# A change to a kernel

A Trainium2 kernel in Tile. Each change is traced through the code before it is run; then its result is given, and at the end why.

## The inputs

From the reference program:

~~~python
kernel_name = 'mk_decoder_preln_d1_seqx_r4_195fe3'
~~~

The reference program's inputs, by name, type and shape:

~~~text
x: float32 [16, 128, 1024]
ctx_4096: float32 [16, 128, 1024]
L0_attn_Wq: float32 [1024, 1024]
L0_attn_Wk: float32 [1024, 256]
L0_attn_Wv: float32 [1024, 256]
L0_attn_Wo: float32 [1024, 1024]
L0_ffn_W_res: float32 [16, 1024]
L0_ffn_W_pre: float32 [4, 1024]
L0_ffn_W_post: float32 [4, 1024]
L0_ffn_H_res_base: float32 [4, 4]
L0_ffn_H_pre_base: float32 [4]
L0_ffn_H_post_base: float32 [4]
L0_ffn_gate: float32 [1]
L0_ffn_W_branch: float32 [256, 256]
~~~

## The kernel

This version passes the check below.

~~~python
import heapq
import math
from contextlib import ExitStack
import numpy as np
import concourse.bass as bass
import concourse.tile as tile
from concourse import mybir
from concourse._compat import with_exitstack
FP = mybir.dt.float32
FR = mybir.dt.float32r
BF = mybir.dt.bfloat16
AF = mybir.ActivationFunctionType
ALU = mybir.AluOpType
AX = mybir.AxisListType
PSUM = bass.MemoryType.PSUM
DRAM = bass.MemoryType.DRAM
B, L, D = 16, 128, 1024
NK = D // 128
HD, NH, NKV = 32, 32, 8
TG = 4
W = TG * 128
NQKV = D + 2 * NKV * HD
ENDS = [7, 13, 16]
TOPK = 9
ITERS = 50
REFRESH = 7
TAU = 0.1
LN_EPS = 1e-5
RMS_EPS = 1.1920929e-07
PERIOD = 33
T_S, T_MX, T_M, T_ST, T_PT, T_SUM, T_DIV, T_OUT = 0, 3.29, 13.22, 1.0, 2.56, 54.8, 422239.83, 5.08
T_LN, T_X, T_DEL, T_TOP, T_WT, T_X2, T_DLD = 7.24, 5, 0, 9.35, 3.53, 2.3, 1.0
T_Z, T_ZT, T_LT, T_LOG, T_XP, T_XPT = 15, 2.82, 0.76, 8.03, 14.22, 1.18
SKS, MIXS = [45.0, 257.52, 400.81, 8, 8, 8], [11.22, 56.61, 24.78, 4, 4, 4]
NB = dict(mz=2, mx=1, hm=1, z=1, pt=4, xt=3, sv=2, s=2, P=2, qn=1, kept=2, corr=2, wT=2, ch=2, c=3, R=2)
HEAD = [[], [0], [1], [1, 0]]
SPEC = [[0, 0, 0, 0], [1, 1, 1, 1], [1, 1, 1, 1], [1, 1, 1, 1]]
BATCHES = 16
NF, SQ = 2, 0
XPA, YA = 0, 2
NEWT = 1
ACC, RSA = 1, 0
T_FILL, T_SPEC = 39.7, 24.48
REUSE, LNA = 'tile', 11
SKPS = [3, 0, 0, 0, 0, 0]
BIG = 3.0e38
NEG = -1.0e30
FIRST = ["ident", "cos", "sin", "f_c", "f_u"]
SECOND = ["mask", "f_k", "f_w", "g", "ge", "go", "sel"]
def constant_matrices():
    m = {}
    inv = (1.0 / np.float32(500000.0) ** (np.arange(0, HD, 2, dtype=np.float32) / np.float32(HD))).astype(np.float32)
    freqs = (np.arange(L, dtype=np.float32)[:, None] * inv[None]).astype(np.float32)
    m["cos"] = np.repeat(np.cos(freqs).T, 8, 0)
    m["sin"] = np.repeat(np.sin(freqs).T, 8, 0)
    p = np.arange(128)
    m["mask"] = np.where(p[None] > p[:, None], NEG, 0.0)
    m["ident"] = np.eye(128)
    t, f = np.arange(128)[:, None], np.arange(64)[None]
    sign = (-1.0) ** t
    even = 2 * np.pi * ((t * f) % 128) / 128
    odd = 2 * np.pi * ((t * (2 * f + 1)) % 256) / 256
    im = -np.sin(even)
    im[:, :1] = sign
    m["f_k"] = np.concatenate([np.cos(even), im], 1)
    m["f_c"] = m["f_k"].copy()
    m["f_c"][127, 0] += 128
    m["f_w"] = np.concatenate([np.cos(odd), -np.sin(odd)], 1)
    m["f_u"] = m["f_w"].copy()
    m["f_u"][127] -= m["f_w"].sum(0)
    g = np.concatenate([np.cos(even), -np.sin(even)], 1).T * 2 / 128
    g[0], g[64] = 0, sign[:, 0] / 128
    m["g"] = g
    ge = np.concatenate([np.cos(even), np.sin(even)], 1).T / 128
    ge[0], ge[64] = 1 / 256, sign[:, 0] / 256
    m["ge"] = ge
    m["go"] = np.concatenate([np.cos(odd), np.sin(odd)], 1).T / 128
    m["sel"] = (p[:, None] % 32 == p[None]) * 1.0
    return np.ascontiguousarray(np.stack([m[k] for k in FIRST + SECOND], 1).astype(np.float32))
def constant_tokens():
    return np.repeat(np.eye(32, dtype=np.float32), 4, 0)
@with_exitstack
def tile_decoder(ctx: ExitStack, tc, x, cx, wqkv, wo, wlog, base, gate, wb, mats, toks, zero, eye4, out):
    nc = tc.nc
    ACT, DVE, POOL, PE, SP = nc.scalar, nc.vector, nc.gpsimd, nc.tensor, nc.sync
    ACT.preload_act_table_set("natural_log_exp_and_others")
    SPQ = (SP, ACT)[SQ]
    cpool = ctx.enter_context(tc.tile_pool(name="const", bufs=1))
    small = ctx.enter_context(tc.tile_pool(name="small", bufs=3))
    dram = ctx.enter_context(tc.tile_pool(name="dram", bufs=1, space=DRAM))
    ident = cpool.tile([128, 128], FP, name="ident")
    qd = [dram.tile([TG, 2, 4, 2, 128, 128], FP, name=f"qd{g}") for g in range(B // TG)]
    kd = [dram.tile([TG, 2, 2, 128, 128], FP, name=f"kd{g}") for g in range(B // TG)]
    vd = [dram.tile([128, 256], FP, name=f"vd{b}") for b in range(B)]
    sd = dram.tile([B, 2, 2, 128, D], FP, name="sd")
    def rsqrt(v, eps):
        ve = small.tile([128, 1], FP, name="ve")
        DVE.tensor_scalar_add(ve, v, eps)
        r = small.tile([128, 1], FP, name="r")
        ACT.activation(r, ve, AF.Ln)
        r0 = small.tile([128, 1], FP, name="r0")
        ACT.activation(r0, r, AF.Exp, scale=-0.5)
        h = small.tile([128, 1], FP, name="h")
        DVE.tensor_scalar(h, r0, ve, r0, ALU.mult, ALU.mult)
        DVE.tensor_scalar(h, h, -0.5, 1.5, ALU.mult, ALU.add)
        r1 = small.tile([128, 1], FP, name="r1")
        DVE.tensor_scalar_mul(r1, r0, h)
        return r1
    def layernorm(o, i):
        st = small.tile([128, 2, 6], FP, name="st")
        for n in range(2):
            DVE.bn_stats(st[:, n, :], i[:, n * 512 : (n + 1) * 512])
        mv = small.tile([128, 2], FP, name="mv")
        DVE.bn_aggr(mv, st)
        r = rsqrt(mv[:, 1:2], LN_EPS)
        DVE.tensor_scalar(o, i, mv[:, 0:1], r, ALU.subtract, ALU.mult)
        return mv[:, 1:2], r
    def layernorm_act(o, i, sums, norm):
        mean = small.tile([128, 1], FP, name="mean")
        DVE.tensor_scalar(mean, sums[:, 0:1], sums[:, 1:2], -1.0 / D, ALU.add, ALU.mult)
        var = small.tile([128, 1], FP, name="var")
        ACT.activation(o, i, AF.Square, bias=mean, accum_out=var)
        DVE.tensor_scalar_mul(var, var, 1.0 / D)
        r = rsqrt(var, LN_EPS)
        if norm:
            DVE.tensor_scalar_mul(mean, mean, r)
            ACT.activation(o, i, AF.Identity, bias=mean, scale=r)
        else:
            DVE.tensor_scalar(o, i, mean, r, ALU.add, ALU.mult)
        return var, r
    def over(a, n):
        return a.unsqueeze(2).to_broadcast([128, a.shape[1], n])
    def repeat(a, n):
        return a.unsqueeze(1).to_broadcast([128, n, a.shape[1]])
    context = ExitStack()
    p2 = context.enter_context(tc.tile_pool(name="att2", bufs=2, side="right"))
    ps_f = ctx.enter_context(tc.tile_pool(name="ps_f", bufs=3, space=PSUM))
    with ExitStack() as att:
        xp = att.enter_context(tc.tile_pool(name="xs", bufs=2))
        wp = att.enter_context(tc.tile_pool(name="w", bufs=1))
        ps_mm = att.enter_context(tc.tile_pool(name="ps_mm", bufs=5, space=PSUM))
        am = p2.tile([128, len(FIRST) - 1, 128], FP, name="am", bufs=1)
        A = {k: am[:, i, :] for i, k in enumerate(FIRST[1:])}
        wh = wp.tile([128, NK, NQKV], FR, name="wh")
        wl = wp.tile([128, NK, NQKV], FR, name="wl")
        nc.scalar.dma_start(out=ident, in_=mats[:, 0, :])
        nc.scalar.dma_start(out=am, in_=mats[:, 1 : len(FIRST), :])
        def weights(j, n):
            k, c = slice(n * 4, n * 4 + 4), slice(j * 256, (j + 1) * 256)
            raw = p2.tile([128, 4, 256], FP, name="raw", padded_shape=[128, 4, 256])
            (SP, nc.scalar)[n].dma_start(out=raw, in_=wqkv[j, n])
            ACT.copy(wh[:, k, c], raw)
            (DVE, POOL)[n].tensor_sub(wl[:, k, c], raw, wh[:, k, c].bitcast(FP))
        def transposed(b, xh, xl):
            xt = p2.tile([128, D], FP, name="xt")
            SP.dma_start(out=xt, in_=x[b])
            layernorm(xt, xt)
            at = slice(b % TG * 128, (b % TG + 1) * 128)
            for h in range(2):
                tp = ps_f.tile([128, 4, 128], FP, name="ps")
                for k in range(4):
                    PE.transpose(tp[:, k, :], xt[:, (4 * h + k) * 128 : (4 * h + k + 1) * 128], ident)
                ACT.copy(xh[h][:, :, at], tp)
                DVE.tensor_sub(xl[h][:, :, at], tp, xh[h][:, :, at].bitcast(FP))
        def spectra(b):
            cb = p2.tile([128, D], FP, name="raw")
            SP.dma_start(out=cb, in_=cx[b])
            for i, m in enumerate(("f_c", "f_u")):
                re, im = sd[b, i, 0], sd[b, i, 1]
                F = p2.tile([128, D], FP, name="F", bufs=NF)
                for n in range(2):
                    cols = slice(n * 512, (n + 1) * 512)
                    ps = ps_f.tile([128, 512], FP, name="ps")
                    PE.matmul(ps, lhsT=A[m], rhs=cb[:, cols], start=True, stop=True)
                    ACT.copy(F[:, cols], ps)
                SPQ.dma_start(out=re[0:64, :], in_=F[0:64, :])
                o = 1 - i
                if o:
                    SPQ.dma_start(out=re[64:65, :], in_=F[64:65, :])
                SPQ.dma_start(out=re[64 + o : 128, :], in_=F[o:64, :])
                for h in range(2):
                    SPQ.dma_start(out=im[64 * h + o : 64 * h + 64, :], in_=F[64 + o : 128, :])
        four = lambda a: a.rearrange("p (t l) -> p t l", t=TG)
        def rotated(xh, xl, col, d):
            xs = []
            for u in range(2):
                ps = ps_mm.tile([128, W], FP, name="mm")
                c = slice(col + u * 128, col + (u + 1) * 128)
                for k in range(NK):
                    h, r = xh[k // 4][:, k % 4, :], xl[k // 4][:, k % 4, :]
                    PE.matmul(ps, lhsT=wh[:, k, c], rhs=h, start=k == 0, stop=False)
                    PE.matmul(ps, lhsT=wh[:, k, c], rhs=r, start=False, stop=False)
                    PE.matmul(ps, lhsT=wl[:, k, c], rhs=h, start=False, stop=k == NK - 1)
                xs.append(ps)
            co, si = repeat(A["cos"], TG), repeat(A["sin"], TG)
            for u in range(2):
                a = p2.tile([128, W], FP, name="ra")
                DVE.tensor_mul(four(a), four(xs[0]), (co, si)[u])
                b = p2.tile([128, W], FP, name="rb")
                DVE.tensor_mul(four(b), four(xs[1]), (si, co)[u])
                POOL.tensor_tensor(a, a, b, (ALU.subtract, ALU.add)[u])
                hi = p2.tile([128, W], FR, name="hi")
                ACT.copy(hi, a)
                lo = p2.tile([128, W], FR, name="lo")
                POOL.tensor_sub(lo, a, hi.bitcast(FP))
                for i, o in enumerate((hi, lo)):
                    SP.dma_start(out=d[:, i, u].rearrange("b c t -> c b t"), in_=four(o.bitcast(FP)))
        def values(g, xh, xl):
            for t in range(TG):
                ps = ps_mm.tile([128, 256], FP, name="mm", padded_shape=[128, W])
                at = slice(t * 128, (t + 1) * 128)
                for k in range(NK):
                    h, r = xh[k // 4][:, k % 4, at], xl[k // 4][:, k % 4, at]
                    vh, vl = wh[:, k, D + 256 :], wl[:, k, D + 256 :]
                    PE.matmul(ps, lhsT=h, rhs=vh, start=k == 0, stop=False)
                    PE.matmul(ps, lhsT=r, rhs=vh, start=False, stop=False)
                    PE.matmul(ps, lhsT=h, rhs=vl, start=False, stop=k == NK - 1)
                v = p2.tile([128, 256], FP, name="v", bufs=1)
                ACT.copy(v, ps)
                SP.dma_start(out=vd[g * TG + t], in_=v)
        def tokens(g):
            xh = [xp.tile([128, 4, W], FR, name=f"xh{h}") for h in range(2)]
            xl = [xp.tile([128, 4, W], FR, name=f"xl{h}") for h in range(2)]
            for t in range(TG):
                transposed(g * TG + t, xh, xl)
                yield xh, xl
        done = [0]
        def more_spectra(n):
            for _ in range(n):
                if done[0] < B:
                    spectra(done[0])
                    done[0] += 1
        blocks = iter([(j, n) for j in (4, 5, 0, 1, 2, 3) for n in range(2)])
        def more_weights(n):
            for _ in range(n):
                if (j := next(blocks, None)) is not None:
                    weights(*j)
        SP.dma_start(out=sd[:, 0, 1, 0:128:64, :], in_=zero)
        for t, ahead in enumerate(tokens(0)):
            for what in HEAD[t]:
                (more_weights if what else more_spectra)(1)
        for g in range(B // TG):
            xh, xl = ahead
            coming = iter(tokens(g + 1) if g + 1 < B // TG else ())
            more_weights(2)
            rotated(xh, xl, D, kd[g])
            more_weights(2)
            values(g, xh, xl)
            for p in range(4):
                more_weights(2)
                rotated(xh, xl, p * 256, qd[g][:, :, p])
                more_spectra(SPEC[g][p])
                ahead = next(coming, None)
    wp = ctx.enter_context(tc.tile_pool(name="wo", bufs=1, reuse_waits=REUSE))
    q1 = ctx.enter_context(tc.tile_pool(name="seq1", bufs=1, reuse_waits=REUSE))
    q2 = ctx.enter_context(tc.tile_pool(name="seq2", bufs=2, reuse_waits=REUSE))
    q3 = ctx.enter_context(tc.tile_pool(name="seq3", bufs=3, reuse_waits=REUSE))
    late = []
    def q_late():
        if not late:
            more_spectra(B)
            context.close()
            late.append(ctx.enter_context(tc.tile_pool(name="late", bufs=1, side="right", reuse_waits=REUSE)))
        return late[0]
    sk = ctx.enter_context(tc.tile_pool(name="sink", bufs=1, reuse_waits=REUSE))
    ps_sc = ctx.enter_context(tc.tile_pool(name="ps_sc", bufs=2, space=PSUM, reuse_waits=REUSE))
    ps_av = ctx.enter_context(tc.tile_pool(name="ps_av", bufs=1, space=PSUM, reuse_waits=REUSE))
    ps_o = ctx.enter_context(tc.tile_pool(name="ps_o", bufs=1, space=PSUM, reuse_waits=REUSE))
    bm = wp.tile([128, len(SECOND), 128], FP, name="bm")
    M = {k: bm[:, i, :] for i, k in enumerate(SECOND)}
    base_sb = wp.tile([128, 24], FP, name="base_sb")
    gate_sb = wp.tile([128, 1], FP, name="gate_sb")
    toks_sb = wp.tile([128, 32], FP, name="toks_sb")
    eye_sb = wp.tile([128, 16], FP, name="eye_sb")
    wlog_sb = wp.tile([128, NK, 32], FP, name="wlog_sb")
    wb_sb = wp.tile([128, 2, 256], FP, name="wb_sb")
    woh = wp.tile([128, NK, D], FR, name="woh")
    wol = wp.tile([128, NK, D], FR, name="wol")
    identb = wp.tile([128, 128], BF, name="identb")
    maskb = wp.tile([128, 128], BF, name="maskb")
    ones = wp.tile([128, 32], FP, name="ones")
    KS = [wp.tile([98, NKV * 128], FR, name=f"ks{i}") for i in range(2)]
    SP.dma_start(out=bm, in_=mats[:, len(FIRST) :, :])
    nc.scalar.dma_start(out=base_sb, in_=base.partition_broadcast(128))
    nc.scalar.dma_start(out=gate_sb, in_=gate.partition_broadcast(128))
    nc.scalar.dma_start(out=toks_sb, in_=toks)
    nc.scalar.dma_start(out=eye_sb, in_=eye4.partition_broadcast(128))
    nc.scalar.dma_start(out=wlog_sb, in_=wlog.rearrange("(k p) n -> p k n", p=128))
    nc.scalar.dma_start(out=wb_sb, in_=wb.rearrange("(k p) n -> p k n", p=128))
    DVE.tensor_copy(identb, ident)
    DVE.tensor_copy(maskb, M["mask"])
    POOL.memset(ones, 1.0)
    NINTH = [wp.tile([128, 4, 8], FP, name=f"ninth{i}") for i in range(3)]
    for i in range(3):
        POOL.memset(NINTH[i], -BIG)
    turn = [0]
    two = wp.tile([128, 1], FP, name="two")
    POOL.memset(two, 2.0)
    for i in range(2):
        POOL.memset(KS[i][96:98, :].bitcast(FP), 1.0)
    def weights_out(c):
        raw = q2.tile([128, D], FP, name="sv", bufs=NB["sv"], padded_shape=[128, D])
        SP.dma_start(out=raw, in_=wo[c * 128 : (c + 1) * 128, :])
        ACT.copy(woh[:, c, :], raw)
        (DVE, POOL)[c % 2].tensor_sub(wol[:, c, :], raw, woh[:, c, :].bitcast(FP))
    sg = wp.tile([128, 1], FP, name="sg")
    DVE.tensor_scalar(sg, gate_sb, -1.0, 87.0, ALU.mult, ALU.min)
    ACT.activation(sg, sg, AF.Exp)
    DVE.tensor_scalar_add(sg, sg, 1.0)
    sig = wp.tile([128, 1], FP, name="sig")
    DVE.reciprocal(sig, sg)
    rest = wp.tile([128, 1], FP, name="rest")
    DVE.tensor_scalar(rest, sig, -1.0, 1.0, ALU.mult, ALU.add)
    diag = wp.tile([128, 16], FP, name="diag")
    DVE.tensor_scalar_mul(diag, eye_sb, rest)
    scale = 1.0 / math.sqrt(HD)
    max_d = [[dram.tile([2, 16, 128], FP, name=f"mx{b}_{f}") for f in range(2)] for b in range(B)]
    def keys(b):
        g, t = divmod(b, TG)
        ks = KS[b % 2]
        rows = kd[g][t].rearrange("i u (d h) t -> i (u d) (h t)", h=8)
        for r, i in enumerate((0, 1, 0)):
            SP.dma_start(out=ks[32 * r : 32 * r + 32, :].bitcast(FP), in_=rows[i])
        return ks
    def queries(b, f):
        g, t = divmod(b, TG)
        qs = q2.tile([98, 2, 1024], FR, name="qs")
        rows = qd[g][t, :, 2 * f : 2 * f + 2].rearrange("i p u (d h) t -> i (u d) p (h t)", h=8)
        for r, i in enumerate((0, 0, 1)):
            SP.dma_start(out=qs[32 * r : 32 * r + 32].bitcast(FP), in_=rows[i])
        return qs.rearrange("r p c -> r (p c)")
    def maxima(b, ks, qs, f):
        mx = small.tile([128, 16], FP, name="mx")
        for s in range(4):
            g = 4 * f + s
            sc = ps_sc.tile([128, 4, 128], FP, name="sc")
            PE.matmul(sc, lhsT=identb, rhs=repeat(maskb, 4), start=True, stop=False)
            for j in range(4):
                h = 4 * s + j
                PE.matmul(
                    sc[:, j, :],
                    lhsT=qs[0:96, h * 128 : (h + 1) * 128],
                    rhs=ks[0:96, g * 128 : (g + 1) * 128],
                    start=False,
                    stop=j == 3,
                )
            DVE.tensor_reduce(mx[:, 4 * s : 4 * s + 4], sc, AX.X, ALU.max)
            yield T_S
        yield T_MX
        tp = ps_sc.tile([16, 128], FP, name="sc", padded_shape=[128, 512])
        PE.transpose(tp, mx, ident)
        nh = q2.tile([16, 128], FR, name="nh")
        ACT.activation(nh, tp, AF.Copy, scale=-1.0)
        nl = q2.tile([16, 128], FR, name="nl")
        DVE.scalar_tensor_tensor(nl, tp, -1.0, nh.bitcast(FP), ALU.mult, ALU.subtract)
        for i, o in enumerate((nh, nl)):
            SP.dma_start(out=max_d[b][f][i], in_=o.bitcast(FP))
        SP.dma_start(out=qs[96:98, :].bitcast(FP), in_=max_d[b][f].rearrange("i h t -> i (h t)"))
    def attended(b, ks, qs, v, f):
        pts = []
        for s in range(4):
            g = 4 * f + s
            st = ps_sc.tile([128, 512], FP, name="sc")
            PE.matmul(
                st, lhsT=ks[:, g * 128 : (g + 1) * 128], rhs=qs[:, s * 512 : (s + 1) * 512], start=True, stop=True
            )
            pt = q3.tile([128, 4, 128], FP, name="pt", bufs=NB["pt"])
            ACT.activation(pt.rearrange("p j t -> p (j t)"), st, AF.Exp, scale=scale)
            POOL.affine_select(
                pt, pt, pattern=[[0, 4], [1, 128]], compare_op=ALU.is_ge, fill=0.0, base=0, channel_multiplier=-1
            )
            pts.append(pt)
            yield T_ST
        yield T_PT
        sm = ps_av.tile([128, 512], FP, name="sm")
        for s, pt in enumerate(pts):
            PE.matmul(sm[32 * s : 32 * s + 32, :], lhsT=ones, rhs=pt, start=True, stop=True)
        av = ps_av.tile([128, 512], FP, name="av")
        for s, pt in enumerate(pts):
            n = (4 * f + s) * HD
            PE.matmul(av[32 * s : 32 * s + 32, :], lhsT=v[:, n : n + HD], rhs=pt, start=True, stop=True)
        R = q2.tile([128, 512], FP, name="R", bufs=NB["R"])
        ACT.activation(R, sm, AF.Ln)
        ACT.activation(R, R, AF.Exp, scale=-1.0)
        c = q2.tile([128, 512], FP, name="c", bufs=NB["c"])
        if NEWT == 0:
            DVE.tensor_mul(c, R, av)
        elif NEWT == 1:
            DVE.scalar_tensor_tensor(c, R, -1.0, sm, ALU.mult, ALU.mult)
            DVE.scalar_tensor_tensor(R, c, 2.0, R, ALU.add, ALU.mult)
            DVE.tensor_mul(c, R, av)
        elif NEWT == 3:
            e = q2.tile([128, 512], FP, name="e", bufs=1)
            DVE.tensor_mul(e, R, sm)
            DVE.tensor_mul(c, R, av)
            DVE.scalar_tensor_tensor(c, e, -2.0, c, ALU.add, ALU.mult)
        else:
            e = q2.tile([128, 512], FP, name="e", bufs=1)
            DVE.tensor_mul(e, R, sm)
            DVE.tensor_mul(c, R, av)
            if NEWT == 2:
                ACT.activation(e, e, AF.Identity, bias=two, scale=-1.0)
            else:
                POOL.tensor_scalar(e, e, -1.0, 2.0, ALU.mult, ALU.add)
            POOL.tensor_mul(c, c, e)
        ch = q2.tile([128, 512], FR, name="ch", bufs=NB["ch"])
        ACT.copy(ch, c)
        cl = q2.tile([128, 512], FR, name="cl", bufs=NB["ch"])
        POOL.tensor_sub(cl, c, ch.bitcast(FP))
        return ch, cl
    def added(xt, n, ps, sums, sign=1.0):
        o = xt[:, n * 512 : (n + 1) * 512]
        DVE.scalar_tensor_tensor(o, ps, sign, o, ALU.mult, ALU.add, accum_out=sums[:, n : n + 1])
    def projected_out(xt, cs, n, sums):
        cols = slice(n * 512, (n + 1) * 512)
        ps = ps_o.tile([128, 512], FP, name="o")
        for k in range(NK):
            h, r = (a[:, (k % 4) * 128 : (k % 4 + 1) * 128] for a in cs[k // 4])
            PE.matmul(ps, lhsT=h, rhs=woh[:, k, cols], start=k == 0, stop=False)
            PE.matmul(ps, lhsT=r, rhs=woh[:, k, cols], start=False, stop=False)
            PE.matmul(ps, lhsT=h, rhs=wol[:, k, cols], start=False, stop=k == NK - 1)
        added(xt, n, ps, sums, -1.0 if NEWT == 3 else 1.0)
    def cross(b, i, of, m, cols):
        ps = ps_f.tile([128, 512], FP, name="ps")
        PE.matmul(ps, lhsT=M[m], rhs=of, start=True, stop=True)
        v = q2.tile([128, 2, 512], FP, name="sv", bufs=NB["sv"], padded_shape=[128, 2, 512])
        SP.dma_start(out=v, in_=sd[b, i, :, :, cols].rearrange("r p c -> p r c"))
        s = q_late().tile([128, 512], FP, name="s", bufs=NB["s"])
        ACT.copy(s[0:64, :], ps[64:128, :])
        ACT.activation(s[64:128, :], ps[0:64, :], AF.Copy, scale=-1.0)
        P = q_late().tile([128, 512], FP, name="P", bufs=NB["P"])
        DVE.tensor_mul(P, v[:, 0, :], ps)
        POOL.tensor_mul(s, s, v[:, 1, :])
        POOL.tensor_add(P, P, s)
        return P
    def delays(b, qn, cols):
        P = cross(b, 0, qn[:, cols], "f_k", cols)
        yield T_X
        cps = ps_f.tile([128, 4, 128], FP, name="ps")
        for i in range(4):
            PE.matmul(cps[:, i, :], lhsT=P[:, i * 128 : (i + 1) * 128], rhs=M["g"], start=True, stop=True)
        corr = q2.tile([128, 4, 128], FP, name="corr", bufs=NB["corr"])
        ACT.copy(corr, cps)
        top = small.tile([128, 4, 8], FP, name="top")
        kept = q2.tile([128, 4, 128], FP, name="kept", bufs=NB["kept"])
        for i in range(4):
            DVE.max(top[:, i, :], corr[:, i, :])
            DVE.match_replace(kept[:, i, :], top[:, i, :], corr[:, i, :], -BIG)
        ninth = NINTH[turn[0] % len(NINTH)]
        turn[0] += 1
        DVE.tensor_reduce(ninth[:, :, 0], kept, AX.X, ALU.max)
        neg = small.tile([128, 4], FP, name="neg")
        POOL.tensor_scalar_mul(neg, top[:, :, 0], -1.0)
        ex = small.tile([128, 4, TOPK], FP, name="ex")
        DVE.tensor_sub(ex[:, :, 0:8], top, top[:, :, 0:1].to_broadcast([128, 4, 8]))
        DVE.tensor_sub(ex[:, :, 8], ninth[:, :, 0], top[:, :, 0])
        ACT.activation(ex, ex, AF.Exp)
        rs = small.tile([128, 4], FP, name="rs")
        DVE.tensor_reduce(rs, ex, AX.X, ALU.add)
        DVE.reciprocal(rs, rs)
        for i in range(4):
            DVE.match_replace(kept[:, i, :], ninth[:, i, :], kept[:, i, :], -BIG)
            ACT.activation(corr[:, i, :], corr[:, i, :], AF.Exp, bias=neg[:, i : i + 1])
            if RSA:
                ACT.activation(corr[:, i, :], corr[:, i, :], AF.Copy, scale=rs[:, i : i + 1])
        if not RSA:
            POOL.tensor_mul(corr, corr, over(rs, 128))
        DVE.scalar_tensor_tensor(kept, kept, -BIG, corr, ALU.is_equal, ALU.mult)
        return kept
    def delayed(b, xt, cols, kept, sums):
        tp = ps_f.tile([128, 4, 128], FP, name="ps")
        for i in range(4):
            PE.transpose(tp[:, i, :], kept[:, i, :], ident)
        wT = q_late().tile([128, 512], FP, name="wT", bufs=NB["wT"])
        ACT.copy(wT, tp.rearrange("p i l -> p (i l)"))
        yield T_WT
        pe = cross(b, 0, wT, "f_k", cols)
        yield T_X2
        po = cross(b, 1, wT, "f_w", cols)
        yield T_X
        o = ps_f.tile([128, 512], FP, name="ps")
        PE.matmul(o, lhsT=M["ge"], rhs=pe, start=True, stop=False)
        PE.matmul(o, lhsT=M["go"], rhs=po, start=False, stop=True)
        added(xt, cols.start // 512, o, sums)
    xd = [dram.tile([128, D], FP, name=f"xd{b}") for b in range(B)]
    zd = [dram.tile([128, D], FP, name=f"zd{b}") for b in range(B)]
    hd = [dram.tile([128, 4, 4], FP, name=f"hd{b}") for b in range(B)]
    def logits(b, xt, lg, sums):
        if YA == 2:
            SP.dma_start(out=out[b], in_=xt)
        z = q_late().tile([128, D], FP, name="z", bufs=NB["z"])
        var, r = layernorm_act(z, xt, sums, LNA & 8) if LNA & 2 else layernorm(z, xt)
        SP.dma_start(out=zd[b], in_=z)
        ms = small.tile([128, 1], FP, name="ms")
        DVE.tensor_scalar(ms, r, var, r, ALU.mult, ALU.mult)
        r = rsqrt(ms, RMS_EPS)
        yield T_Z
        zT = q_late().tile([128, NK, 128], FP, name="zT")
        for h in range(2):
            tp = ps_f.tile([128, 4, 128], FP, name="ps")
            for k in range(4):
                PE.transpose(tp[:, k, :], z[:, (4 * h + k) * 128 : (4 * h + k + 1) * 128], ident)
            ACT.copy(zT[:, 4 * h : 4 * h + 4, :], tp)
        yield T_ZT
        ps = ps_f.tile([128, 128], FP, name="ps", padded_shape=[128, 512])
        for k in range(NK):
            s = slice(32 * (k % 4), 32 * (k % 4) + 32)
            PE.matmul(ps[s, :], lhsT=wlog_sb[:, k, :], rhs=zT[:, k, :], start=k < 4, stop=k >= 4)
        lT = q1.tile([128, 128], FP, name="lT")
        ACT.copy(lT, ps)
        yield T_LT
        ps = ps_f.tile([128, 24], FP, name="ps", padded_shape=[128, 512])
        PE.matmul(ps, lhsT=lT, rhs=M["sel"][:, 0:24], start=True, stop=True)
        DVE.scalar_tensor_tensor(lg, ps, r, base_sb, ALU.mult, ALU.add)
        return z
    def branch(b, xt, z, lg):
        hp = small.tile([128, 2, 4], FP, name="hp")
        l4 = lg[:, 16:24].rearrange("p (k n) -> p k n", k=2)
        mx = small.tile([128, 2], FP, name="mx2")
        DVE.tensor_reduce(mx, l4, AX.X, ALU.max)
        DVE.tensor_sub(hp, l4, mx.unsqueeze(2).to_broadcast([128, 2, 4]))
        ACT.activation(hp, hp, AF.Exp)
        DVE.tensor_reduce(mx, hp, AX.X, ALU.add)
        rx = small.tile([128, 2], FP, name="rx")
        DVE.reciprocal(rx, mx)
        DVE.tensor_mul(hp, hp, rx.unsqueeze(2).to_broadcast([128, 2, 4]))
        xp = q_late().tile([128, 256], FP, name="xp")
        if XPA:
            xs = q_late().tile([128, 2, 256], FP, name="xs")
            ACT.activation(xp, z[:, 0:256], AF.Copy, scale=hp[:, 0, 0:1])
            for n in range(1, 4):
                o = xs[:, n % 2, :]
                ACT.activation(o, z[:, n * 256 : (n + 1) * 256], AF.Copy, scale=hp[:, 0, n : n + 1])
                POOL.tensor_add(xp, xp, o)
        else:
            DVE.tensor_scalar_mul(xp, z[:, 0:256], hp[:, 0, 0:1])
            for n in range(1, 4):
                DVE.scalar_tensor_tensor(xp, z[:, n * 256 : (n + 1) * 256], hp[:, 0, n : n + 1], xp, ALU.mult, ALU.add)
        yield T_XP
        tp = ps_f.tile([128, 2, 128], FP, name="ps", padded_shape=[128, 4, 128])
        for k in range(2):
            PE.transpose(tp[:, k, :], xp[:, k * 128 : (k + 1) * 128], ident)
        xpT = q_late().tile([128, 2, 128], FP, name="xpT")
        ACT.copy(xpT, tp)
        yield T_XPT
        ps = ps_f.tile([128, 256], FP, name="ps", padded_shape=[128, 512])
        for k in range(2):
            PE.matmul(ps, lhsT=xpT[:, k, :], rhs=wb_sb[:, k, :], start=k == 0, stop=k == 1)
        if YA:
            ys = q_late().tile([128, 4, 256], FP, name="mx", bufs=NB["mx"])
            for i in range(4):
                ACT.activation(ys[:, i, :], ps, AF.Copy, scale=hp[:, 1, i : i + 1])
            if YA == 2:
                POOL.dma_start(out=out[b], in_=ys.rearrange("p i c -> p (i c)"), accum_op=ALU.add)
                return
            POOL.tensor_add(xt, xt, ys.rearrange("p i c -> p (i c)"))
        else:
            for i in range(4):
                o = xt[:, i * 256 : (i + 1) * 256]
                DVE.scalar_tensor_tensor(o, ps, hp[:, 1, i : i + 1], o, ALU.mult, ALU.add)
        SP.dma_start(out=out[b] if ACC else xd[b], in_=xt)
    def sinkhorn(Z, n, gi):
        flat = lambda a: a.rearrange("p t i j -> p (t i) j")
        turned = lambda a: a.rearrange("p t i j -> p t j i")
        of_cols = lambda a: a.unsqueeze(2).to_broadcast([128, n, 4, 4])
        uv = sk.tile([128, 2, n, 4], FP, name=f"uv{gi % 2}")
        un, vn = uv[:, 0], uv[:, 1]
        P = sk.tile([128, n, 4, 4], FP, name=f"P{gi % 2}")
        for rows in (True, False):
            m = sk.tile([128, n, 4], FP, name=f"m{gi % 2}")
            m_over = over(m.rearrange("p t i -> p (t i)"), 4)
            l = sk.tile([128, n, 4], FP, name=f"l{gi % 2}")
            if rows:
                DVE.tensor_reduce(m, Z, AX.X, ALU.max)
                DVE.tensor_sub(flat(P), flat(Z), m_over)
            else:
                DVE.tensor_sub(flat(P), flat(Z), over(un.rearrange("p t i -> p (t i)"), 4))
                DVE.tensor_reduce(m, turned(P), AX.X, ALU.max)
                DVE.tensor_sub(P, P, of_cols(m))
            ACT.activation(P, P, AF.Exp)
            DVE.tensor_reduce(l, P if rows else turned(P), AX.X, ALU.add)
            ACT.activation(l, l, AF.Ln)
            DVE.tensor_add(un if rows else vn, m, l)
        assert (ITERS - 1) % REFRESH == 0
        for block in range((ITERS - 1) // REFRESH):
            DVE.tensor_sub(flat(P), flat(Z), over(un.rearrange("p t i -> p (t i)"), 4))
            DVE.tensor_sub(P, P, of_cols(vn))
            ACT.activation(P, P, AF.Exp)
            prod = sk.tile([128, 2, n, 4], FP, name=f"prod{gi % 2}", bufs=2)
            for it in range(REFRESH):
                s = sk.tile([128, 2, n, 4], FP, name=f"s{gi % 2}", bufs=2)
                r = sk.tile([128, 2, n, 4], FP, name=f"r{gi % 2}", bufs=2)
                DVE.tensor_reduce(s[:, 0], P, AX.X, ALU.add)
                DVE.reciprocal(r[:, 0], s[:, 0])
                (POOL if SKPS[gi] & 1 else DVE).tensor_mul(flat(P), flat(P), over(r[:, 0].rearrange("p t i -> p (t i)"), 4))
                DVE.tensor_reduce(s[:, 1], turned(P), AX.X, ALU.add)
                DVE.reciprocal(r[:, 1], s[:, 1])
                (POOL if SKPS[gi] & 2 else DVE).tensor_mul(P, P, of_cols(r[:, 1]))
                if it == 0:
                    POOL.tensor_copy(prod, s)
                else:
                    POOL.tensor_mul(prod, prod, s)
            if block < (ITERS - 1) // REFRESH - 1:
                ACT.activation(prod, prod, AF.Ln)
                DVE.tensor_add(uv, uv, prod)
            yield SKS[gi]
        return P
    def mixed(bs, lg):
        n, gi = len(bs), ENDS.index(bs[-1] + 1)
        Z = sk.tile([128, n, 4, 4], FP, name=f"Z{gi % 2}")
        DVE.tensor_scalar_mul(Z.rearrange("p t i j -> p t (i j)"), lg[:, :, 0:16], 1.0 / TAU)
        H = (yield from sinkhorn(Z, n, gi)).rearrange("p t i j -> p t (i j)")
        DVE.scalar_tensor_tensor(H, H, sig, repeat(diag, n), ALU.mult, ALU.add)
        HT = sk.tile([128, n, 4, 4], FP, name=f"HT{gi % 2}")
        POOL.tensor_copy(HT, H.rearrange("p t (i j) -> p t j i", i=4))
        for t, b in enumerate(bs):
            SP.dma_start(out=hd[b], in_=HT[:, t])
        yield 4
        for t, b in enumerate(bs):
            hs = small.tile([128, 4, 4], FP, name="hs")
            SP.dma_start(out=hs, in_=hd[b].rearrange("(k t) j i -> (t j) k i", k=4))
            z = q_late().tile([128, 4, 256], FP, name="mz", bufs=NB["mz"])
            SP.dma_start(out=z, in_=zd[b].rearrange("(k t) (j c) -> (t j) k c", k=4, j=4))
            xt = q_late().tile([128, 4, 256], FP, name="mx", bufs=NB["mx"])
            if not ACC:
                SP.dma_start(out=xt, in_=xd[b].rearrange("(k t) (j c) -> (t j) k c", k=4, j=4))
            hm = q_late().tile([128, 4, 32, 4], FP, name="hm", bufs=NB["hm"])
            POOL.tensor_mul(
                hm,
                hs.unsqueeze(2).to_broadcast([128, 4, 32, 4]),
                toks_sb.unsqueeze(1).unsqueeze(3).to_broadcast([128, 4, 32, 4]),
            )
            for h in range(2):
                ps = ps_f.tile([128, 2, 256], FP, name="ps")
                for k in range(2):
                    PE.matmul(
                        ps[:, k, :],
                        lhsT=hm[:, 2 * h + k].rearrange("p t i -> p (t i)"),
                        rhs=z[:, 2 * h + k, :],
                        start=True,
                        stop=True,
                    )
                if ACC:
                    ACT.copy(xt[:, 2 * h : 2 * h + 2, :], ps)
                else:
                    DVE.tensor_add(xt[:, 2 * h : 2 * h + 2, :], xt[:, 2 * h : 2 * h + 2, :], ps)
            o = out[b].rearrange("(k t) (j c) -> (t j) k c", k=4, j=4)
            if ACC:
                POOL.dma_start(out=o, in_=xt, accum_op=ALU.add)
            else:
                SP.dma_start(out=o, in_=xt)
            yield MIXS[gi]
    groups = [list(range(a, e)) for a, e in zip([0, *ENDS], ENDS)]
    cols = [slice(0, 512), slice(512, 1024)]
    lgs = {}
    def batch(b):
        if b == 0:
            for c in range(NK):
                weights_out(c)
        ks = keys(b)
        QS = []
        for f in range(2):
            QS.append(queries(b, f))
            yield from maxima(b, ks, QS[f], f)
        v = q2.tile([128, 256], FP, name="v")
        SP.dma_start(out=v, in_=vd[b])
        yield T_M
        cs = []
        for f in range(2):
            cs.append((yield from attended(b, ks, QS[f], v, f)))
        yield T_SUM
        xt = q_late().tile([128, D], FP, name="xt", bufs=NB["xt"])
        SP.dma_start(out=xt, in_=x[b])
        sums = small.tile([128, 2], FP, name="sums", bufs=8)
        for n in range(2):
            projected_out(xt, cs, n, sums)
            yield T_OUT
        qn = q_late().tile([128, D], FP, name="qn", bufs=NB["qn"])
        layernorm_act(qn, xt, sums, LNA & 4) if LNA & 1 else layernorm(qn, xt)
        yield T_LN
        kept = []
        for c in cols:
            kept.append((yield from delays(b, qn, c)))
            yield T_DEL
        yield T_TOP
        sums = small.tile([128, 2], FP, name="sums", bufs=8)
        for c, k in zip(cols, kept):
            yield from delayed(b, xt, c, k, sums)
        yield T_DLD
        bs = next(bs for bs in groups if b in bs)
        if b == bs[0]:
            lgs[bs[0]] = sk.tile([128, len(bs), 24], FP, name="lg", bufs=2)
        lg = lgs[bs[0]][:, b - bs[0], :]
        z = yield from logits(b, xt, lg, sums)
        yield T_LOG
        yield from branch(b, xt, z, lg)
        if b == bs[-1]:
            yield 0.0
            yield from mixed(bs, lgs[bs[0]])
    def fill():
        while done[0] < B and not late:
            more_spectra(1)
            yield T_SPEC
    flows = [(b * PERIOD, b, batch(b)) for b in range(BATCHES)] + [(T_FILL, B, fill())]
    heapq.heapify(flows)
    while flows:
        t, b, flow = heapq.heappop(flows)
        if (wait := next(flow, None)) is not None:
            heapq.heappush(flows, (t + wait, b, flow))
    if not late:
        more_spectra(B)
        context.close()
_OUT = ((B, L, D), np.float32)
def kernel(**inputs):
    import concourse.bacc as bacc
    from concourse.bass_utils import run_bass_kernel_spmd
    a = {k: np.asarray(v) for k, v in inputs.items()}
    wq = a["L0_attn_Wq"].reshape(D, 4, 8, 2, HD // 2).transpose(0, 1, 3, 4, 2).reshape(D, D)
    wk = a["L0_attn_Wk"].reshape(D, 8, 2, HD // 2).transpose(0, 2, 3, 1).reshape(D, 256)
    wo = a["L0_attn_Wo"].reshape(2, 4, 4, HD, D).transpose(0, 2, 1, 3, 4).reshape(D, D)
    wlog = np.concatenate([a["L0_ffn_W_res"], a["L0_ffn_W_pre"], a["L0_ffn_W_post"], np.zeros((8, D), np.float32)]).T
    base = np.concatenate(
        [a["L0_ffn_H_res_base"].reshape(-1), a["L0_ffn_H_pre_base"], a["L0_ffn_H_post_base"]]
    )
    given = {
        "x": a["x"],
        "cx": a["ctx_4096"],
        "wqkv": np.concatenate([wq, wk, a["L0_attn_Wv"]], 1).reshape(2, 4, 128, 6, 256).transpose(3, 0, 2, 1, 4),
        "wo": wo,
        "wlog": wlog,
        "base": base,
        "gate": a["L0_ffn_gate"],
        "wb": a["L0_ffn_W_branch"],
        "mats": constant_matrices(),
        "toks": constant_tokens(),
        "zero": np.zeros((B, 2, D), np.float32),
        "eye4": np.eye(4, dtype=np.float32).reshape(16),
    }
    nc = bacc.Bacc("TRN2", target_bir_lowering=False, num_devices=1)
    arrays, args = {}, []
    for name, v in given.items():
        v = np.ascontiguousarray(v)
        arrays[f"in_{name}"] = v
        args.append(nc.dram_tensor(f"in_{name}", v.shape, mybir.dt.from_np(v.dtype), kind="ExternalInput").ap())
    shape, dtype = _OUT
    args.append(nc.dram_tensor("out_0", shape, mybir.dt.from_np(np.dtype(dtype)), kind="ExternalOutput").ap())
    with tile.TileContext(nc, schedule_with_timeline_sim=True) as tc:
        tile_decoder(tc, *args)
    r = run_bass_kernel_spmd(nc, [arrays], core_ids=[0])
    return r.results[0]["out_0"]
~~~

## The check

Each version is built for the chip and then run in the instruction-level simulator with its race detector on. The run must end, and the outputs must be finite and agree with the reference within bounds. A version can fail by a data race, a semaphore race, a deadlock, NaN or inf, wrong values, a read of memory that it has not written, or a refusal by the build. The simulator fills memory that was never written with NaN and refuses most reads of bytes that still belong to an earlier tile. Tile gives a tile its slot at its first write; tiles of one tag take their slots in the order in which the code first writes them, while other ready work may be reordered; a deadlock over slots is found when the kernel is built.

## Change 1, to the kernel above

~~~diff
--- before.py
+++ after.py
@@ -28,17 +28,16 @@
 LN_EPS = 1e-5
 RMS_EPS = 1.1920929e-07
 PERIOD = 33
-T_S, T_MX, T_M, T_ST, T_PT, T_SUM, T_DIV, T_OUT = 0, 3.29, 13.22, 1.0, 2.56, 54.8, 422239.83, 5.08
+T_S, T_MX, T_M, T_ST, T_PT, T_SUM, T_DIV, T_OUT = 0, 3.29, 13.22, 1.0, 2.56, 46.8, 8.0, 5.08
 T_LN, T_X, T_DEL, T_TOP, T_WT, T_X2, T_DLD = 7.24, 5, 0, 9.35, 3.53, 2.3, 1.0
 T_Z, T_ZT, T_LT, T_LOG, T_XP, T_XPT = 15, 2.82, 0.76, 8.03, 14.22, 1.18
 SKS, MIXS = [45.0, 257.52, 400.81, 8, 8, 8], [11.22, 56.61, 24.78, 4, 4, 4]
-NB = dict(mz=2, mx=1, hm=1, z=1, pt=4, xt=3, sv=2, s=2, P=2, qn=1, kept=2, corr=2, wT=2, ch=2, c=3, R=2)
+NB = dict(mz=2, mx=1, hm=1, z=1, pt=4, xt=3, sv=2, s=2, P=2, qn=1, kept=2, corr=2, wT=2, ch=2, c=2, R=2)
 HEAD = [[], [0], [1], [1, 0]]
 SPEC = [[0, 0, 0, 0], [1, 1, 1, 1], [1, 1, 1, 1], [1, 1, 1, 1]]
 BATCHES = 16
 NF, SQ = 2, 0
 XPA, YA = 0, 2
-NEWT = 1
 ACC, RSA = 1, 0
 T_FILL, T_SPEC = 39.7, 24.48
 REUSE, LNA = 'tile', 11
@@ -101,10 +100,10 @@
         r0 = small.tile([128, 1], FP, name="r0")
         ACT.activation(r0, r, AF.Exp, scale=-0.5)
         h = small.tile([128, 1], FP, name="h")
-        DVE.tensor_scalar(h, r0, ve, r0, ALU.mult, ALU.mult)
+        DVE.scalar_tensor_tensor(h, r0, ve, r0, ALU.mult, ALU.mult)
         DVE.tensor_scalar(h, h, -0.5, 1.5, ALU.mult, ALU.add)
         r1 = small.tile([128, 1], FP, name="r1")
-        DVE.tensor_scalar_mul(r1, r0, h)
+        DVE.tensor_mul(r1, r0, h)
         return r1
     def layernorm(o, i):
         st = small.tile([128, 2, 6], FP, name="st")
@@ -123,7 +122,7 @@
         DVE.tensor_scalar_mul(var, var, 1.0 / D)
         r = rsqrt(var, LN_EPS)
         if norm:
-            DVE.tensor_scalar_mul(mean, mean, r)
+            DVE.tensor_mul(mean, mean, r)
             ACT.activation(o, i, AF.Identity, bias=mean, scale=r)
         else:
             DVE.tensor_scalar(o, i, mean, r, ALU.add, ALU.mult)
@@ -294,8 +293,6 @@
     for i in range(3):
         POOL.memset(NINTH[i], -BIG)
     turn = [0]
-    two = wp.tile([128, 1], FP, name="two")
-    POOL.memset(two, 2.0)
     for i in range(2):
         POOL.memset(KS[i][96:98, :].bitcast(FP), 1.0)
     def weights_out(c):
@@ -314,6 +311,9 @@
     diag = wp.tile([128, 16], FP, name="diag")
     DVE.tensor_scalar_mul(diag, eye_sb, rest)
     scale = 1.0 / math.sqrt(HD)
+    sum_d, inv_d = (
+        [[dram.tile([4, 512], FP, name=f"{k}{b}_{f}") for f in range(2)] for b in range(B)] for k in ("sum", "inv")
+    )
     max_d = [[dram.tile([2, 16, 128], FP, name=f"mx{b}_{f}") for f in range(2)] for b in range(B)]
     def keys(b):
         g, t = divmod(b, TG)
@@ -356,7 +356,7 @@
         for i, o in enumerate((nh, nl)):
             SP.dma_start(out=max_d[b][f][i], in_=o.bitcast(FP))
         SP.dma_start(out=qs[96:98, :].bitcast(FP), in_=max_d[b][f].rearrange("i h t -> i (h t)"))
-    def attended(b, ks, qs, v, f):
+    def attended(b, ks, qs, v, f, todo, cs):
         pts = []
         for s in range(4):
             g = 4 * f + s
@@ -372,45 +372,38 @@
             pts.append(pt)
             yield T_ST
         yield T_PT
+        if f:
+            cs.append(divided(*todo.pop()))
         sm = ps_av.tile([128, 512], FP, name="sm")
         for s, pt in enumerate(pts):
             PE.matmul(sm[32 * s : 32 * s + 32, :], lhsT=ones, rhs=pt, start=True, stop=True)
+        sums = q2.tile([128, 512], FP, name="sums", bufs=1)
+        ACT.copy(sums, sm)
+        SP.dma_start(out=sum_d[b][f], in_=sums[0:128:32, :])
+        few = small.tile([128, 16], FP, name="few")
+        SP.dma_start(out=few, in_=sum_d[b][f].rearrange("s (p c) -> (s p) c", c=16))
         av = ps_av.tile([128, 512], FP, name="av")
         for s, pt in enumerate(pts):
             n = (4 * f + s) * HD
             PE.matmul(av[32 * s : 32 * s + 32, :], lhsT=v[:, n : n + HD], rhs=pt, start=True, stop=True)
+        inv = small.tile([128, 16], FP, name="inv")
+        DVE.reciprocal(inv, few)
+        SP.dma_start(out=inv_d[b][f].rearrange("s (p c) -> (s p) c", c=16), in_=inv)
         R = q2.tile([128, 512], FP, name="R", bufs=NB["R"])
-        ACT.activation(R, sm, AF.Ln)
-        ACT.activation(R, R, AF.Exp, scale=-1.0)
+        for s in range(4):
+            SP.dma_start(out=R[32 * s : 32 * s + 32, :], in_=inv_d[b][f][s].partition_broadcast(32))
+        todo.append((R, av))
+    def divided(R, av):
         c = q2.tile([128, 512], FP, name="c", bufs=NB["c"])
-        if NEWT == 0:
-            DVE.tensor_mul(c, R, av)
-        elif NEWT == 1:
-            DVE.scalar_tensor_tensor(c, R, -1.0, sm, ALU.mult, ALU.mult)
-            DVE.scalar_tensor_tensor(R, c, 2.0, R, ALU.add, ALU.mult)
-            DVE.tensor_mul(c, R, av)
-        elif NEWT == 3:
-            e = q2.tile([128, 512], FP, name="e", bufs=1)
-            DVE.tensor_mul(e, R, sm)
-            DVE.tensor_mul(c, R, av)
-            DVE.scalar_tensor_tensor(c, e, -2.0, c, ALU.add, ALU.mult)
-        else:
-            e = q2.tile([128, 512], FP, name="e", bufs=1)
-            DVE.tensor_mul(e, R, sm)
-            DVE.tensor_mul(c, R, av)
-            if NEWT == 2:
-                ACT.activation(e, e, AF.Identity, bias=two, scale=-1.0)
-            else:
-                POOL.tensor_scalar(e, e, -1.0, 2.0, ALU.mult, ALU.add)
-            POOL.tensor_mul(c, c, e)
+        DVE.tensor_mul(c, R, av)
         ch = q2.tile([128, 512], FR, name="ch", bufs=NB["ch"])
         ACT.copy(ch, c)
         cl = q2.tile([128, 512], FR, name="cl", bufs=NB["ch"])
         POOL.tensor_sub(cl, c, ch.bitcast(FP))
         return ch, cl
-    def added(xt, n, ps, sums, sign=1.0):
+    def added(xt, n, ps, sums):
         o = xt[:, n * 512 : (n + 1) * 512]
-        DVE.scalar_tensor_tensor(o, ps, sign, o, ALU.mult, ALU.add, accum_out=sums[:, n : n + 1])
+        DVE.scalar_tensor_tensor(o, ps, 1.0, o, ALU.mult, ALU.add, accum_out=sums[:, n : n + 1])
     def projected_out(xt, cs, n, sums):
         cols = slice(n * 512, (n + 1) * 512)
         ps = ps_o.tile([128, 512], FP, name="o")
@@ -419,7 +412,7 @@
             PE.matmul(ps, lhsT=h, rhs=woh[:, k, cols], start=k == 0, stop=False)
             PE.matmul(ps, lhsT=r, rhs=woh[:, k, cols], start=False, stop=False)
             PE.matmul(ps, lhsT=h, rhs=wol[:, k, cols], start=False, stop=k == NK - 1)
-        added(xt, n, ps, sums, -1.0 if NEWT == 3 else 1.0)
+        added(xt, n, ps, sums)
     def cross(b, i, of, m, cols):
         ps = ps_f.tile([128, 512], FP, name="ps")
         PE.matmul(ps, lhsT=M[m], rhs=of, start=True, stop=True)
@@ -492,7 +485,7 @@
         var, r = layernorm_act(z, xt, sums, LNA & 8) if LNA & 2 else layernorm(z, xt)
         SP.dma_start(out=zd[b], in_=z)
         ms = small.tile([128, 1], FP, name="ms")
-        DVE.tensor_scalar(ms, r, var, r, ALU.mult, ALU.mult)
+        DVE.scalar_tensor_tensor(ms, r, var, r, ALU.mult, ALU.mult)
         r = rsqrt(ms, RMS_EPS)
         yield T_Z
         zT = q_late().tile([128, NK, 128], FP, name="zT")
@@ -665,9 +658,11 @@
         v = q2.tile([128, 256], FP, name="v")
         SP.dma_start(out=v, in_=vd[b])
         yield T_M
-        cs = []
+        cs, todo = [], []
         for f in range(2):
-            cs.append((yield from attended(b, ks, QS[f], v, f)))
+            yield from attended(b, ks, QS[f], v, f, todo, cs)
+        yield T_DIV
+        cs.append(divided(*todo.pop()))
         yield T_SUM
         xt = q_late().tile([128, D], FP, name="xt", bufs=NB["xt"])
         SP.dma_start(out=xt, in_=x[b])
~~~

### Trace

1. The diff in order.
 - Constants: T_SUM goes from 54.8 to 46.8, T_DIV becomes 8.0, NB `c` goes from 3 to 2, and NEWT goes.
 - `rsqrt`, `layernorm_act`, `logits`: [128,1] products change from `tensor_scalar` forms to `scalar_tensor_tensor` or `tensor_mul`.
 - Tile `two` is removed.
 - New DRAM tiles `sum{b}_{f}` and `inv{b}_{f}` of [4,512].
 - `attended` gains `todo, cs`, a q2 tag `sums` (bufs 1), and small tags `few` and `inv` ([128,16], bufs 3). R is filled by four DMAs instead of Ln/Exp.
 - `divided` is split out; tags c, ch, cl move into it.
 - `added` loses `sign`.
 - `batch` yields T_DIV and then calls `divided` for f=1.

2. Are the small products still the same numbers? `DVE.scalar_tensor_tensor(h, r0, ve, r0, ALU.mult, ALU.mult)` follows the operand order out, in0, scalar, in1 seen in `added`, so h = (r0*ve)*r0. `ms` is (r*var)*r. `tensor_mul(r1, r0, h)` and the in-place `tensor_mul(mean, mean, r)` multiply equal [128,1] shapes. Both SBUF inputs start at partition 0, so the Trainium skill's hang rule for two inputs in different quadrants does not apply.

3. Are removed names still read? `two` was read only under NEWT == 2, which is gone. `sign` was passed only by `projected_out`, now `added(xt, n, ps, sums)`. `divided` is defined after `attended` but before any `batch` generator runs. The generator expression unpacks exactly two lists, for "sum" and "inv", with distinct names.

4. Data path of the denominator. `PE.matmul(sm[32 * s : 32 * s + 32, :], lhsT=ones, rhs=pt...)` leaves 32 equal rows for each s. `ACT.copy(sums, sm)` moves all 128 rows to SBUF, so no DMA touches PSUM. `sums[0:128:32, :]` selects partitions 0, 32, 64, 96: four rows, matching [4,512]. The partition step is in dim 0, the dimension from which a DMA takes partitions.

5. Reshape: `"s (p c) -> (s p) c", c=16` gives p=32 and 128 rows of 16. Row 32s+p holds sum s, columns 16p to 16p+15. For s=0, p=0 it is columns 0..15 of the first row; for s=3, p=31 it is columns 496..511 of the last. `inv` is written through the same view, so inv_d[s] is the reciprocal of row s. `R[32*s : 32*s+32]` takes `inv_d[b][f][s].partition_broadcast(32)`, [32,512], for s=0..3, covering all 128 partitions. R, few and inv are each fully written before they are read.

6. Can the DRAM round trip race? The skill's DMA page says two DMAs on one queue are not ordered in completion. Here `sum_d` and `inv_d` are tiles of the `dram` pool, so the write to `sum_d[b][f]` and the read into `few` form a tracked RAW pair, as do the `inv` store and the four R loads. The passing `max_d` path uses this shape of access. Each (b,f) has its own DRAM tile, so there is no reuse hazard.

7. Does the av bank (bufs=1) outlive its slot? Times for batch b start at 33b. The two `maxima` take 2×3.29 = 6.58; T_M brings 19.80; `attended` f=0 takes 4×1.0+2.56 and writes av at 26.36. For f=1, at 32.92, `cs.append(divided(*todo.pop()))` comes before the new sm and av. The last `divided` is at 40.92. Batch b+1 first writes av at 59.36. Thus every av is read before the next av is written in code order. The same intervals hold for a middle batch and for b=15. R (bufs 2) follows the same order, and q2 `sums` (bufs 1) is drained by its DMA each time.

8. Can c with two buffers deadlock with ch? ch and cl (2 each) of batch b are held until `projected_out`, at 40.92+46.8 = 87.72 and 92.80, the same times as before since 32.92+54.8 = 87.72. Batch b+1 asks for ch at 65.92 and 73.92, so those copies wait while c(b+1,0) and c(b+1,1) occupy both c slots. The next c is b+2's at 98.92, after both projections of b in code. The projections of b read only ch/cl of b, woh, wol and xt, none of which needs c or ch of b+1. They free both ch slots, then the c slots drain. No cycle closes; meanwhile both multiplications of b+1 can already have released av.

9. PSUM banks: ps_f 3, ps_sc 2, sm and av 2, ps_o 1, total 8 as before. sm is read only by one ACT copy; DVE multiplies R from SBUF with av from PSUM, a single PSUM tensor input.

10. Space, in bytes per partition. First phase: wh and wl 98304, xs 65536, att2 44032, ident 512, sum 208384. small with 32-byte padding: 928×3 + 256 = 3040, plus few and inv 2×64×3 = 384, giving 3424. Total 211808 against about 208 KiB, so it fits. Second phase: ident 512, small 3424, wo 81888, seq1 512, seq2 55296, seq3 8192, late 53248, sink 7200: 210272, below the limit too. In seq2 the new `sums` (2048) exactly replaces the third c buffer.

11. Can the SP queue hang, since the `inv` store waits on DVE, which waits on `few` from SP? The chain is sums store, few load, reciprocal, inv store, R loads, each depending only on earlier ones; no return edge exists.

12. Values: each causal row includes the diagonal and the row maximum is subtracted, so the sum is positive and about 1 or more. The direct reciprocal replaces exp(-ln) with a Newton step. `projected_out` reads cs[0] for f=0 and cs[1] for f=1, in the order appended.

13. Weighing: no fault was found. The riskiest access is the held `av` with one slot, closed by `cs.append(divided(*todo.pop()))` ahead of the next `sm` and `av`, and by T_DIV = 8.0 lying well before the next batch. The tighter c ring is closed by the projections of b being independent of b+1. The forecast is that the version passes; residual doubt lies in how the builder takes the stepped partition slice.

Verdict before the run: it passes the check (chance of passing: 88 in 100).

### Result

The version passed the check. It also gave the right result on a Trainium2 chip.

## Why change 1 passed

A near version deadlocked:

~~~text
DeadlockException: Deadlock detected!
Tile v_3668 (needed by I-3669, InstDMACopy from kernel.py::656) is waiting for a slot of tag 'v' (without tag= or offset=, a tile's tag is its name) of pool 'seq2' (bufs=2); all of that tag's slots are held by v_3273, v_3431.
Tile qs_3379 (needed by I-3380, InstDMACopy from kernel.py::330) is waiting for a slot of tag 'qs' (without tag= or offset=, a tile's tag is its name) of pool 'seq2' (bufs=2); all of that tag's slots are held by qs_3231, qs_3321.
[cut]
~~~

From that version to this one (the hunks that bear on the fault; 4 others are left out):

~~~diff
--- before.py
+++ after.py
@@ -391,5 +393,6 @@
         for s in range(4):
             SP.dma_start(out=R[32 * s : 32 * s + 32, :], in_=inv_d[b][f][s].partition_broadcast(32))
-        yield T_DIV
+        todo.append((R, av))
+    def divided(R, av):
         c = q2.tile([128, 512], FP, name="c", bufs=NB["c"])
         DVE.tensor_mul(c, R, av)
@@ -656,7 +659,9 @@
         SP.dma_start(out=v, in_=vd[b])
         yield T_M
-        cs = []
+        cs, todo = [], []
         for f in range(2):
-            cs.append((yield from attended(b, ks, QS[f], v, f)))
+            yield from attended(b, ks, QS[f], v, f, todo, cs)
+        yield T_DIV
+        cs.append(divided(*todo.pop()))
         yield T_SUM
         xt = q_late().tile([128, D], FP, name="xt", bufs=NB["xt"])
~~~

The place most easily broken is the `sc` ring (two slots) against the `qs` ring (two slots). `maxima` writes its `sc` tile first with `PE.matmul(sc, lhsT=identb, ...)`, which needs no `qs`. A later batch can therefore take `sc` slots and then wait for `qs`.

In the near version `yield T_DIV` (8.0) stood inside `attended`, between the two halves. Batch b's second-half scores came at 34.36, 35.36, 36.36 and 37.36 after its start. Batch b+1, starting at 33, reached `maxima` for f=1 at 36.29, and with T_S = 0 wrote four `sc` tiles there. Its `qs` needed the slot of batch b's second `qs`, still to be read by the scores at 36.36 and 37.36. Those needed `sc` slots that come later in code order: a cycle.

The message fits: `qs_3379` waits while `qs_3231` and `qs_3321` hold, likely batch 0's second, batch 1's first and batch 1's second waiting. `v_3668` waits behind two `v` tiles still held. The `sc` entry is likely in the part cut off.

In this version `attended` ends in `todo.append((R, av))`, and `yield T_DIV` follows both halves in `batch`. The scores come at 26.36 to 29.36, before 33. The deciding rule, first writes of one tag in code order, comes from the check's text.

The trace in hindsight. Step 7 decided most: its times, 26.36 and 32.92, put the second half before the next batch starts at 33, though it tested only `av`, `R` and `sums`. The `sc` and `qs` rings, where the near version stopped, were not examined; step 8's "No cycle closes" covers only c and ch. Step 13 is false in "T_DIV = 8.0 lying well before the next batch": the last `divided` is at 40.92, after batch b+1 starts at 33; only that batch's `av` write, at 59.36, lies later. The byte sums of step 10 recount correctly. The result settles the doubt over `sums[0:128:32, :]`, and the chip run was right too.

To carry over. When a yield is moved in interleaved flows, recompute when each flow first writes every shared tag, and check that a later flow cannot take slots (here `sc`) before waiting on a tile (here `qs`) whose holder still needs those slots.
